# A change to a kernel

A Trainium2 kernel in raw Bass. Each change is traced through the code before it is run; then its result is given, and at the end why.

## The inputs

From the reference program:

~~~python
kernel_name = 'mk_rec_standalone_d1_rec_r8_0dc4d7'
~~~

The reference program's inputs, by name, type and shape:

~~~text
r_x_idx: int32 [2048, 26]
L0_rec_embed_table: float32 [26, 12500, 16]
L0_rec_w1_table: float32 [26, 12500]
L0_rec_w1_bias: float32 [1]
L0_rec_mlp_w1: float32 [416, 400]
L0_rec_mlp_b1: float32 [400]
L0_rec_mlp_w2: float32 [400, 400]
L0_rec_mlp_b2: float32 [400]
L0_rec_mlp_w3: float32 [400, 1]
L0_rec_mlp_b3: float32 [1]
L0_rec_cin_w0: float32 [128, 26, 26]
L0_rec_cin_w1: float32 [128, 128, 26]
L0_rec_cin_w2: float32 [128, 128, 26]
L0_rec_lin_w: float32 [384, 1]
L0_rec_lin_b: float32 [1]
~~~

## The kernel

This version passes the check below. Parts that the changes do not touch are left out, as marked.

~~~python
from contextlib import ExitStack
import numpy as np
import concourse.bass as bass
from concourse import mybir
F32 = mybir.dt.float32
F32R = mybir.dt.float32r
F16 = mybir.dt.float16
I32 = mybir.dt.int32
ALU = mybir.AluOpType
ACT = mybir.ActivationFunctionType
AX = mybir.AxisListType
P = 128
BANK = 512
QUAD = BANK // P
GROUPS = (9, 9, 8)
LOOKS = 4
FIRST_LOOK = 2
LATER = 2
EARLY = 18
PER_UNIT = 2
COLS = 98
WIDE = 26
SHARES = 4
def look_tables():
    rows = np.arange(P)[:, None] + P * np.arange(SHARES)[None, :]
    return rows.astype(np.float32), np.broadcast_to(np.arange(WIDE, dtype=np.float32), (P, WIDE))
def pair_tables(f_all, step, low, lin_row):
    first = [sum(GROUPS[:g]) for g in range(3)]
    within = [(first[g] + i, first[g] + j) for g in range(3) for i in range(GROUPS[g]) for j in range(i, GROUPS[g])]
    cross = [(first[g] + i, first[h] + j) for g, h in ((0, 1), (0, 2), (1, 2))
             for i in range(GROUPS[g]) for j in range(GROUPS[h])]
    nw = len(within)
    place = {p: n for n, p in enumerate(within)}
    columns = within + [None, cross[-1]] + cross[:-1] + [(x,) for x in range(f_all)]
    pick = np.zeros((P, 2, len(columns)), np.float32)
    for e in range(2):
        for c, pair in enumerate(columns):
            if pair is None:
                pick[f_all, e, c] = pick[low + f_all, e, c] = 1.0
            else:
                for x in pair:
                    pick[step * e + x, e, c] = 1.0
                    pick[low + step * e + x, e, c] = 1.0
    to_sq = np.zeros((P, 3, P), np.float32)
    for g in range(3):
# ... lines 46 to 71 left out
def deepfm_cin_kernel(nc, x_idx, rows, w1_bias, mlp_w1, mlp_b1, mlp_w2, mlp_b2, mlp_w3, mlp_b3,
                      cin_w0, cin_w1, cin_w2, lin_w, lin_b, out):
    N, F = x_idx.shape
    R = rows.shape[1]
    D = R - 1
    V = rows.shape[0] // F
    K = cin_w0.shape[0]
    H = mlp_w1.shape[1]
    T = N // P
    HALF = F // 2
    N1, N2, N3 = GROUPS
    F2, F3 = N1, N1 + N2
    NW = sum(n * (n + 1) // 2 for n in GROUPS)
    ROW1 = NW
    NROW = NW + 1
    ORD = [N1 * N1, N2 * N2, N3 * N3]
    X12, X13, X23 = N1 * N2, N1 * N3, N2 * N3
    NX_ = X12 + X13 + X23
    WO = [0, ORD[0], ORD[0] + ORD[1]]
    XO = sum(ORD)
    LINO = XO + NX_
    NCOL = LINO + F
    NC = 3
    LIN = 96
    CK = [P, P, LIN + F]
    NQ = 4
    NU = NQ * NC
    NX = 2
    NPROD = NX + NU
    RING = 3
    C8 = D // 2
    STEP = 32
    LO = 2 * STEP
    HR = H - 3 * P
    REST = LO + HR + 1
    HALF_P = P // 2
    LAST = V - COLS * (P - 1)
    YCOL = BANK - T
    assert COLS * P >= V > COLS * (P - 1) and WIDE * SHARES >= COLS and WIDE * R <= YCOL and K * F <= 2 * COLS * R
    assert K == P and F < STEP and 2 * LO == P and STEP * 3 + F <= NROW < P and NX_ - P - 1 == LIN and D == 16 and N % P == 0 and F == sum(GROUPS) and X12 <= P
    with ExitStack() as ctx:
        def sb(name, shape, dt=F32):
            return ctx.enter_context(nc.sbuf_tensor(name, shape, dt))
        def psum(name):
            return ctx.enter_context(nc.psum_tensor(name, [P, BANK], F32))
        def sem(name):
            return ctx.enter_context(nc.semaphore(name))
        BLOCKS = (("y12", 0, 0, WO[1], True, N2, N1, N2),
                  ("y12", 0, X12, XO + X12 + X13, True, N2, N1, N3),
                  ("y12", 1, X12 + X13, XO + X12, False, N1, N2, N3),
                  ("y13", 0, 0, WO[2], True, N3, N1, N3),
                  ("y13", 2, X13, XO, False, N1, N3, N2),
                  ("y23", 1, 0, WO[2], True, N3, N2, N3))
        pick_np, tables_np = pair_tables(F, STEP, LO, LIN)
        pick_dram = nc.inline_tensor(pick_np, name="pick_table").ap()
        tables_dram = nc.inline_tensor(tables_np, name="weight_tables").ap()
        idx_raw = sb("idx_raw", [P, T, F], I32)
        idx_wrap = sb("idx_wrap", [P, T, F])
        row_base = sb("row_base", [P, F], I32)
        row_ix = idx_raw
        EMB = 3
        emb = [sb(f"emb{t}", [P, F, R]) for t in range(EMB)]
        by_pos = sb("by_pos", [P, D, STEP])
# ... lines 135 to 155 left out
        o += 5
        share_row = tables[:, o:o + SHARES]
        o += SHARES
        place = tables[:, o:o + WIDE]
        w0 = room_a[:, 0:F * F].rearrange("p (f g) -> p f g", g=F)
        LW = COLS * R
        w1_space = sb("w1_space", [P, 2 * LW])
        w1 = w1_space[:, 0:K * F].rearrange("p (k f) -> p k f", f=F)
        m1_space = sb("m1_space", [P, 2 * LW])
        m1_raw = m1_space[:, 0:C8 * H].rearrange("p (c h) -> p c h", h=H)
        look_raw = [space[:, LW * i:LW * (i + 1)] for space in (w1_space, m1_space) for i in range(2)]
        look_hi = [sb(f"look_hi{i}", [P, LW], F32R) for i in range(LOOKS)]
        look_lo = [sb(f"look_lo{i}", [P, LW], F32R) for i in range(LOOKS)]
        look_step1 = sb("look_step1", [P, T, LOOKS])
        look_step2 = sb("look_step2", [P, T, LOOKS])
# ... lines 171 to 176 left out
        KEY_TILES = T - FIRST_LOOK - 1
        key_first = sb("key_first", [P, LOOKS, P], F16)
        key_row = w1_space[:, 0:KEY_TILES * LOOKS * P // 2].bitcast(F16).rearrange("p (t i n) -> p t i n", i=LOOKS, n=P)
        key_t = sb("key_t", [T * LOOKS, P], F16)
        one_hot = [sb(f"one_hot{b}", [P, SHARES, P], F32R) for b in range(2)]
        w2 = sb("w2", [P, K, F])
        lin = sb("lin", [P, 3])
        m_lin2 = sb("m_lin2", [P, F + 1])
        b_a = room_a[:, F * F:].rearrange("p (f g) -> p f g", g=F + 1)
        assert LINO + NCOL <= 3 * BANK
        ap_ = sums[:, 0:LINO]
        bp = sums[:, LINO:LINO + NCOL]
        y12 = m1_space[0:X12, 0:NX_]
        y13 = m1_space[0:X13, NX_:NX_ + X13 + X23]
        y23 = m1_space[0:X23, NX_ + X13 + X23:NX_ + X13 + 2 * X23]
        yl = m1_space[0:F, LW:LW + 2 * NX_]
        t_moved = sb("t_moved", [X12, 2, N3])
        t_own = sb("t_own", [X12, N3])
# ... lines 195 to 203 left out
        zt_lo = sb("zt_lo", [P, 3 * STEP + P], F32R)
        m1_hi = sb("m1_hi", [P, C8, H], F32R)
        m1_lo = sb("m1_lo", [P, C8 // 2, H], F32R)
        x_two = sb("x_two", [P, 4, P], F32R)
        m2_raw = w2_space[:, 0:4 * H].rearrange("p (c h) -> p c h", h=H)
        m2_hi = sb("m2_hi", [P, 3, H], F32R)
        m2_lo = sb("m2_lo", [P, 3, H], F32R)
        m2_rest = sb("m2_rest", [REST, H], F32R)
        w3_all = sb("w3_all", [P, H])
        h1 = sb("h1", [P, 3 * P + REST])
        h1t_hi = sb("h1t_hi", [P, 3, P], F32R)
        h1t_lo = sb("h1t_lo", [P, 3, P], F32R)
        h1t_rest = sb("h1t_rest", [REST, P], F32R)
        h2w3 = by_row[:].rearrange("p n w -> p (n w)")[:, 0:H]
        first_all = sb("first_all", [P, F])
        mlp_out = sb("mlp_out", [P, T])
        first = sb("first", [P, T])
        partial = sb("partial", [P, T])
        bias3 = sb("bias3", [P, 3])
        bias = sb("bias", [P, 1])
        y = sb("y", [P, T])
        ones = sb("ones", [P, 1])
        y_dram = [nc.dram_tensor(f"y{n}_scratch", (BLOCKS[n][5] * GROUPS[BLOCKS[n][1]] * BLOCKS[n][6] * BLOCKS[n][7],),
                                 F32).ap() for n in range(len(BLOCKS))]
        yl_dram = nc.dram_tensor("yl_scratch", (F, 2 * NX_), F32).ap()
        key_dram = nc.dram_tensor("key_scratch", (T * LOOKS, P), F16).ap()
        ps_s = [psum(f"ps_s{c}") for c in range(RING)]
        ps_t = psum("ps_t")
        ps_q = [psum("ps_q0"), psum("ps_q1")]
        ps_mlp = psum("ps_mlp")
        ps_y = psum("ps_y")
        idx0_in, idx_in, ix_step, ix_ready = sem("idx0_in"), sem("idx_in"), sem("ix_step"), sem("ix_ready")
        base_ready, tables_in, pick_in = sem("base_ready"), sem("tables_in"), sem("pick_in")
        m2_zeroed = sem("m2_zeroed")
        m1_zeroed, const_ready, moved_zeroed = sem("m1_zeroed"), sem("const_ready"), sem("moved_zeroed")
        w2_in, w1_in, w0_in = [sem(f"w2_in{h}") for h in range(2)], [sem(f"w1_in{h}") for h in range(2)], sem("w0_in")
        lin_in, m1_in, m2_in, small_in = sem("lin_in"), sem("m1_in"), sem("m2_in"), sem("small_in")
        m_done, m_copied, b_done, b_copied = sem("m_done"), sem("m_copied"), sem("b_done"), sem("b_copied")
        ap_ready, bp_ready = sem("ap_ready"), sem("bp_ready")
        t_copied = sem("t_copied")
        y_blocks, yl_block, s_blocks = sem("y_blocks"), sem("yl_block"), sem("s_blocks")
        y_copied, y_stored = sem("y_copied"), [sem(f"y_stored{n}") for n in range(7)]
        moved_in, t_in = [sem(f"moved_in{g}") for g in range(3)], sem("t_in")
        t_step, total_ready = sem("t_step"), sem("total_ready")
        by_row_done, by_row_copied = sem("by_row_done"), sem("by_row_copied")
        za_done, zlin_done = sem("za_done"), sem("zlin_done")
        zw_hi_ready, zw_lo_ready = sem("zw_hi_ready"), sem("zw_lo_ready")
        zt_hi_ready, zt_lo_ready = sem("zt_hi_ready"), sem("zt_lo_ready")
        m1_hi_ready, m2_hi_ready = sem("m1_hi_ready"), sem("m2_hi_ready")
        m1_lo_ready, m2_lo_ready, bias_ready = sem("m1_lo_ready"), sem("m2_lo_ready"), sem("bias_ready")
        look_zeroed, look_in, look_step = sem("look_zeroed"), [sem(f"look_in{i}") for i in range(LOOKS)], sem("look_step")
        look_hi_ready, look_lo_ready = sem("look_hi_ready"), sem("look_lo_ready")
        keys_out, keys_copied, keys_stored = sem("keys_out"), sem("keys_copied"), sem("keys_stored")
        keys_first_in, keys_in = sem("keys_first_in"), [sem(f"keys_in{b}") for b in range(2)]
        one_hot_ready, rows_out = sem("one_hot_ready"), sem("rows_out")
        look_masked, looked = sem("look_masked"), sem("looked")
        gathered = [sem(f"gathered{t}") for t in range(T)]
        gathered_late = sem("gathered_late")
        by_pos_ready = sem("by_pos_ready")
        filled = sem("filled")
        hi_ready = sem("hi_ready")
        lo_ready = sem("lo_ready")
        x32_ready = sem("x32_ready")
        quad_done, q_bank_free = sem("quad_done"), sem("q_bank_free")
        third_done, prod_ready, y_done = sem("third_done"), sem("prod_ready"), sem("y_done")
        tri_prod, tri_added, prod_added, folds = sem("tri_prod"), sem("tri_added"), sem("prod_added"), sem("folds")
        h1_zeroed = sem("h1_zeroed")
        h1_done, h1_ready, h1t_done = sem("h1_done"), sem("h1_ready"), sem("h1t_done")
        h1t_hi_ready, h1t_lo_ready = sem("h1t_hi_ready"), sem("h1t_lo_ready")
        h2_done, mlp_done, row_sums = sem("h2_done"), sem("mlp_done"), sem("row_sums")
        partial_ready, y_ready, out_stored = sem("partial_ready"), sem("y_ready"), sem("out_stored")
        def by_row_ps(n):
            return (ps_mlp, ps_y)[n // 4][:, n % 4 * P:(n % 4 + 1) * P]
        def x_no(t, h):
            return NPROD * t + h
        def s_no(t, u):
            return NPROD * t + NX + u
        def x_bank(t):
            return ps_s[(NU + 1) * t % RING]
        def s_bank(t, u):
            return ps_s[((NU + 1) * t + 1 + u) % RING]
        def looks(t):
            return LOOKS if FIRST_LOOK <= t < T else 0
        def look_no(t, i):
            return LOOKS * (t - FIRST_LOOK) + i
        def look_at(t, slot):
            n = LOOKS * t + slot - LATER
            return (FIRST_LOOK + n // LOOKS, n % LOOKS) if 0 <= n < look_no(T, 0) else None
        def looked_by(t):
            return min(max(LOOKS * t + 1 - LATER, 0), look_no(T, 0))
        LOOK_SPLIT = {3: 0, 5: 1, 7: 2, 9: 3}
        ROWS = {0: 0, 3: 1, 6: 2, 9: 3}
        KEYS = {4: 1, 6: 2, 9: 3}
        PICKED = {3: 0, 6: 1, 9: 2}
        CONSTS = 10
        WARM, WARM_FIRST, WARM_LAST = 8, 4, (4, 4)
        MOVES = [3 + 2, 2 + 2, 1 + 2]
        block = ctx.enter_context(nc.Block())
        def leave(eng, n):
            name, g, c0, col, ab, n_b, n_c, n_d = BLOCKS[n]
            n_a, here = GROUPS[g], {"y12": y12, "y13": y13, "y23": y23}[name]
            run = n_c * n_d
            order = [[run, n_a], [n_a * run, n_b]] if ab else [[run, n_b * n_a]]
            eng.dma_start(bass.AP(y_dram[n].tensor, y_dram[n].offset, order + [[1, run]]),
                          here[:, c0:c0 + run]).then_inc(y_stored[n], 16)
        def move(eng, n):
            name, g, c0, col, ab, n_b, n_c, n_d = BLOCKS[n]
            n_a = GROUPS[g]
            eng.wait_ge(y_stored[n], 16)
            eng.dma_start(moved[0:n_a * n_c, g, col:col + n_b * n_d].rearrange("p (b d) -> p b d", d=n_d),
                          bass.AP(y_dram[n].tensor, y_dram[n].offset,
                                  [[n_d, n_a * n_c], [n_a * n_c * n_d, n_b], [1, n_d]])).then_inc(moved_in[g], 16)
        def move_lin(eng, g, col, n, row, offset, st_a):
            n_a = GROUPS[g]
            eng.dma_start(moved[0:n_a * n_a, g, LINO + col:LINO + col + n],
                          bass.AP(yl_dram.tensor, yl_dram.offset + row * 2 * NX_ + offset,
                                  [[st_a, n_a], [2 * NX_, n_a], [1, n]])).then_inc(moved_in[g], 16)
        @block.sync
        def _(sp):
# ... lines 323 to 325 left out
            for h in range(2):
                ls = slice(HALF_P * h, HALF_P * (h + 1))
                sp.dma_start(w2[0:HALF_P, ls], cin_w2[0:HALF_P, ls]).then_inc(w2_in[h], 16)
            sp.wait_ge(w2_in[0], 16 * 2)
            for h in range(2):
                ls = slice(HALF_P * h, HALF_P * (h + 1))
                sp.dma_start(w1[0:HALF_P, ls], cin_w1[0:HALF_P, ls]).then_inc(w1_in[h], 16)
                if h == 0:
                    sp.wait_ge(m1_zeroed, 1)
                    by_step = mlp_w1.rearrange("(c e k) h -> e k c h", e=2, k=F)
                    for e in range(2):
                        sp.dma_start(m1_raw[STEP * e:STEP * e + F, :, :], by_step[e]).then_inc(m1_in, 16)
                    sp.dma_start(m1_raw[F:F + 1, C8 - 2, :], mlp_b1.rearrange("(o h) -> o h", o=1)).then_inc(m1_in, 16)
            sp.dma_start(w0, cin_w0).then_inc(w0_in, 16)
            sp.dma_start(tables[:], tables_dram).then_inc(tables_in, 16)
            sp.dma_start(pick[:].rearrange("p e c -> p (e c)").bitcast(F32), pick_dram).then_inc(pick_in, 16)
            for n, copies in enumerate((1, 1, 1, 2, 2, 3)):
# ... lines 343 to 352 left out
            W = 2 * NX_
# ... lines 354 to 366 left out
            for i in range(LOOKS):
                if i == 2:
                    sp.wait_ge(m2_zeroed, 1)
                    sp.dma_start(m2_raw[:, 0:3, :], mlp_w2[0:3 * P, :].rearrange("(c k) h -> k c h", k=P)).then_inc(m2_in, 16)
                    for r in (0, 32, LO):
                        sp.dma_start(m2_raw[r:r + HR, 3, :], mlp_w2[3 * P:H, :]).then_inc(m2_in, 16)
                    for r in (32, LO):
                        sp.dma_start(m2_raw[r + HR:r + HR + 1, 3, :], mlp_b2.rearrange("(o h) -> o h", o=1)).then_inc(m2_in, 16)
                    sp.wait_ge(look_zeroed, 2)
# ... lines 376 to 378 left out
                for r, r_end in ((0, 112), (112, P - 1)):
                    sp.dma_start(look_raw[i][r:r_end, :], rows[at + r * COLS:at + r_end * COLS, :].rearrange(
                        "(p c) r -> p (c r)", c=COLS)).then_inc(look_in[i], 16)
                sp.dma_start(look_raw[i][P - 1:P, 0:LAST * R], rows[at + (P - 1) * COLS:at + V, :].rearrange(
                    "(p c) r -> p (c r)", c=LAST)).then_inc(look_in[i], 16)
            sp.wait_ge(look_lo_ready, 2)
            o = FIRST_LOOK + 1
            for n, (a, b) in enumerate(((o, o + 2), (o + 2, T))):
# ... lines 387 to 393 left out
        def _(pool):
            pool.iota(row_base[:], pattern=[[V, F]], base=0, channel_multiplier=0).then_inc(base_ready, 1)
            SETUP_STEPS = {16: (m_done, 1), 22: (b_done, 1), 34: (s_blocks, 1), 41: (by_row_done, 1), 47: (za_done, 1)}
            for t in range(T):
# ... lines 398 to 402 left out
                for f in range(F - looks(t)):
                    if F * t + f in SETUP_STEPS:
                        signal, value = SETUP_STEPS[F * t + f]
                        pool.wait_ge(signal, value)
                    if t >= EMB - 1 and f and f % PER_UNIT == 0:
                        behind = s_no(t - EMB, NC + f // PER_UNIT - 1) if t >= EMB else s_no(0, f // PER_UNIT)
                        pool.wait_ge(hi_ready, behind + 1)
                    pool.indirect_dma_start(emb[t % EMB][:, f, :], None, rows,
                                            bass.IndirectOffsetOnAxis(row_ix[:, t, f:f + 1], 0)
                                            ).then_inc(gathered[t] if t < T - 1 or f < EARLY else gathered_late, 16)
        def within(mat, g, width):
            n, s = GROUPS[g], sum(GROUPS[:g])
            base = mat
            return bass.AP(base.tensor, base.offset + s * width + s, [list(base.ap)[0], [width, n], [1, n]])
        def across(mat, g, h, width, swapped=False):
            n, m = GROUPS[g], GROUPS[h]
            s, r = sum(GROUPS[:g]), sum(GROUPS[:h])
            off, st = (r * width + s, [[1, n], [width, m]]) if swapped else (s * width + r, [[width, n], [1, m]])
            return bass.AP(mat.tensor, mat.offset + off, [list(mat.ap)[0]] + st)
        ACROSS = ((0, 1, 0, X12), (0, 2, X12, X13), (1, 2, X12 + X13, X23))
        @block.scalar
        def _(act):
            for c in (2, 1, 0):
                act.dma_start(lin[:, c:c + 1], lin_w[c * K:(c + 1) * K, :]).then_inc(lin_in, 16)
            act.wait_ge(idx0_in, 16)
            for h in range(2):
                ls = slice(HALF_P * h, HALF_P * (h + 1))
                act.dma_start(w2[HALF_P:P, ls], cin_w2[HALF_P:P, ls]).then_inc(w2_in[h], 16)
            act.wait_ge(w2_in[0], 16 * 2)
            for h in range(2):
                ls = slice(HALF_P * h, HALF_P * (h + 1))
                act.dma_start(w1[HALF_P:P, ls], cin_w1[HALF_P:P, ls]).then_inc(w1_in[h], 16)
            act.wait_ge(lin_in, 16 * 3)
            act.activation(m_lin2[:, F:F + 1], lin[:, 1:2], ACT.Copy).then_inc(m_copied, 1)
            act.wait_ge(m_done, 1)
            act.activation(m_lin2[:, 0:F], ps_y[:, 0:F], ACT.Copy).then_inc(m_copied, 1)
            act.dma_start(w3_all[:], mlp_w3.rearrange("h o -> (o h)").partition_broadcast(P)).then_inc(small_in, 16)
            for c, v in enumerate((w1_bias, mlp_b3, lin_b)):
                act.dma_start(bias3[:, c:c + 1], v.partition_broadcast(P)).then_inc(small_in, 16)
            act.wait_ge(m1_in, 16 * 3)
            act.activation(m1_hi[0:LO], m1_raw[0:LO], ACT.Copy).then_inc(m1_hi_ready, 1)
            act.activation(m1_hi[LO:P], m1_raw[0:LO], ACT.Copy).then_inc(m1_hi_ready, 1)
            act.wait_ge(w0_in, 16)
            for g in range(3):
                act.activation(ap_[:, WO[g]:WO[g] + ORD[g]].rearrange("p (i j) -> p i j", j=GROUPS[g]),
                               within(w0, g, F), ACT.Copy).then_inc(ap_ready, 1)
            def sum_first(t):
                act.activation(first_all[:], emb[t % EMB][:, :, D], ACT.Copy,
                               accum_out=first[:, t:t + 1]).then_inc(row_sums, 1)
            def copy_last_early():
                act.wait_ge(gathered[T - 1], 16 * EARLY)
                act.wait_ge(looked, look_no(T - 1, LOOKS))
                for fs in (slice(0, EARLY), slice(F - LOOKS, F)):
                    act.activation(by_pos[:, :, fs], emb[(T - 1) % EMB][:, fs, 0:D].rearrange("p f d -> p d f"), ACT.Copy)
            def copy_last_late():
                fs = slice(EARLY, F - LOOKS)
                act.wait_ge(gathered_late, 16 * (F - LOOKS - EARLY))
                act.activation(by_pos[:, :, fs], emb[(T - 1) % EMB][:, fs, 0:D].rearrange("p f d -> p d f"),
                               ACT.Copy).then_inc(by_pos_ready, 2)
            def copy_by_position(t):
                act.wait_ge(gathered[t], 16 * (F - looks(t)))
                if looks(t):
                    act.wait_ge(looked, look_no(t, LOOKS))
                act.activation(by_pos[:, :, 0:F], emb[t % EMB][:, :, 0:D].rearrange("p f d -> p d f"),
                               ACT.Copy).then_inc(by_pos_ready, 2)
            def x_high(t, h):
                act.wait_ge(filled, x_no(t, NX))
                rs = slice(LO * h, LO * (h + 1))
                act.activation(xt[t % 2][rs, h], x_bank(t)[rs, :].rearrange("p (c n) -> p c n", c=4),
                               ACT.Copy).then_inc(hi_ready, 1)
            def x_full(t):
                act.wait_ge(lo_ready, x_no(t, NX))
                ps = x_bank(t)[:].rearrange("p (c n) -> p c n", c=4)
                act.activation(x32[t % 2][:], ps, ACT.Copy)
                act.activation(x_two[:], ps, ACT.Copy).then_inc(x32_ready, 1)
            def square(t, u):
                q, c = divmod(u, NC)
                ps, k = s_bank(t, u), (P, P, LIN)[c]
                act.wait_ge(filled, s_no(t, u) + 1)
                act.activation(z_hi[0:k, c, :], ps[0:k, :], ACT.Square)
                if c == 2:
                    act.activation(z_hi[LIN:LIN + F, c, :], ps[LIN:LIN + F, :], ACT.Copy)
                if c == 0 and not (t == T - 1 and u == 0):
                    if NQ * t + q >= 2:
                        act.wait_ge(prod_ready, NQ * t + q - 1)
                    act.activation(left[0:k, q % 2, :], ps[0:k, :], ACT.Square)
                act.activation(ps[0:k, :], ps[0:k, :], ACT.Square).then_inc(hi_ready, 1)
            def hidden1(t):
                act.wait_ge(h1_done, t + 1)
                if t == 0:
                    act.wait_ge(const_ready, CONSTS)
                act.activation(h1[:, 0:H], ps_mlp[:, 0:H], ACT.Relu)
                act.activation(h1[:, 3 * P + 32:3 * P + 96 - 32 + HR].rearrange("p (a b) -> p a b", b=HR)[:, 0:3:2, :],
                               ps_mlp[:, 3 * P:H].unsqueeze(1).to_broadcast([P, 2, HR]),
                               ACT.Relu).then_inc(h1_ready, 1)
            def hidden1_high(t):
                act.wait_ge(h1t_done, t + 1)
                act.activation(h1t_rest[:], ps_mlp[0:REST, 3 * P:BANK], ACT.Copy)
                act.activation(h1t_hi[:], ps_mlp[:, 0:3 * P].rearrange("p (c n) -> p c n", c=3),
                               ACT.Copy).then_inc(h1t_hi_ready, 1)
            def look_high(i):
                act.wait_ge(look_in[i], 48)
                act.activation(look_hi[i][:], look_raw[i][:], ACT.Copy).then_inc(look_hi_ready, 1)
            def second_high():
                act.wait_ge(m2_in, 16 * 6)
                act.activation(m2_hi[:], m2_raw[:, 0:3, :], ACT.Copy).then_inc(m2_hi_ready, 1)
                act.activation(m2_rest[:], m2_raw[0:REST, 3, :], ACT.Copy).then_inc(m2_hi_ready, 1)
            def tile(t):
                for u in range(NC, NU):
                    if u == NU - 2 and t + 1 < T - 1:
                        copy_by_position(t + 1)
                    square(t, u)
                    if u == NU - 1 and t + 1 == T - 1:
                        copy_last_early()
                        copy_last_late()
                    if t == 0 and u in LOOK_SPLIT:
                        look_high(LOOK_SPLIT[u])
                    if t == 0 and u == 8:
                        second_high()
                    if u == 5:
# ... lines 523 to 525 left out
            def start_tile(t):
                x_high(t, 0)
                x_high(t, 1)
                square(t, 0)
                x_full(t)
                square(t, 1)
                square(t, 2)
                sum_first(t)
# ... lines 534 to 545 left out
            act.wait_ge(y_blocks, 2)
            act.activation(y13, ps_y[0:X13, 0:X13 + X23], ACT.Copy).then_inc(y_copied, 1)
            act.activation(y23, ps_y[0:X23, X13 + X23:X13 + 2 * X23], ACT.Copy).then_inc(y_copied, 1)
            act.wait_ge(yl_block, 1)
            act.activation(yl, ps_s[2][0:F, 0:2 * NX_], ACT.Copy).then_inc(y_copied, 1)
            act.wait_ge(y_copied, 4)
            act.dma_start(yl_dram, yl).then_inc(y_stored[6], 16)
            act.activation(t_own[:], ps_y[0:X12, BANK - N3:BANK], ACT.Copy).then_inc(t_copied, 1)
            act.wait_ge(keys_out, 1)
            act.activation(key_t[:], ps_s[0][0:T * LOOKS, 0:P], ACT.Copy).then_inc(keys_copied, 1)
# ... lines 556 to 591 left out
        def _(dve):
            dve.wait_ge(base_ready, 1)
            for n, ts in enumerate((slice(0, 1), slice(1, T))):
                dve.wait_ge(idx_in if n else idx0_in, 16)
                dve.tensor_scalar(idx_wrap[:, ts], idx_raw[:, ts], 0.0, float(V), ALU.is_lt,
# ... lines 597 to 601 left out
                dve.scalar_tensor_tensor(row_ix[:, ts], idx_wrap[:, ts], 0.0,
                                         row_base[:].unsqueeze(1).to_broadcast([P, ts.stop - ts.start, F]),
                                         ALU.max, ALU.add).then_inc(ix_ready, 1)
            MAGIC = 12582912.0
            look_base = row_base[:, F - LOOKS:F].unsqueeze(1).to_broadcast([P, T, LOOKS])
            dve.wait_ge(ix_ready, 2)
            dve.tensor_tensor(look_v[:], row_ix[:, :, F - LOOKS:F], look_base, ALU.subtract).then_inc(look_step, 1)
            dve.wait_ge(look_step, 1)
            dve.tensor_scalar(look_step1[:], look_v[:], 1.0 / COLS, (0.5 - COLS / 2) / COLS, ALU.mult,
                              ALU.add).then_inc(look_step, 1)
            dve.wait_ge(look_step, 2)
            dve.tensor_scalar(look_step2[:], look_step1[:], MAGIC, None, ALU.add).then_inc(look_step, 1)
            dve.wait_ge(look_step, 3)
            dve.tensor_scalar(look_row[:], look_step2[:], -MAGIC, None, ALU.add).then_inc(look_step, 1)
            dve.wait_ge(look_step, 4)
            dve.scalar_tensor_tensor(look_col[:], look_row[:], -float(COLS), look_v[:], ALU.mult,
                                     ALU.add).then_inc(look_step, 1)
            dve.wait_ge(look_step, 5)
            dve.tensor_scalar(look_step1[:], look_col[:], 1.0 / WIDE, (0.5 - WIDE / 2) / WIDE, ALU.mult,
                              ALU.add).then_inc(look_step, 1)
            dve.wait_ge(look_step, 6)
            dve.tensor_scalar(look_step2[:], look_step1[:], MAGIC, None, ALU.add).then_inc(look_step, 1)
            dve.wait_ge(look_step, 7)
            dve.tensor_scalar(look_share[:], look_step2[:], -MAGIC, None, ALU.add).then_inc(look_step, 1)
            dve.wait_ge(look_step, 8)
            dve.scalar_tensor_tensor(look_key[:], look_share[:], float(P), look_row[:], ALU.mult,
                                     ALU.add).then_inc(look_step, 1)
            dve.scalar_tensor_tensor(look_place[:], look_share[:], -float(WIDE), look_col[:], ALU.mult,
                                     ALU.add).then_inc(look_step, 1)
            dve.memset(m1_raw[0:LO], 0.0).then_inc(m1_zeroed, 1)
            dve.memset(ones[:], 1.0).then_inc(const_ready, 1)
            dve.memset(by_pos[:, :, F:F + 1], 1.0).then_inc(const_ready, 1)
            dve.memset(by_pos[:, :, F + 1:STEP], 0.0).then_inc(const_ready, 1)
            dve.memset(h1[:, 3 * P + HR:], 0.0).then_inc(h1_zeroed, 1)
            dve.wait_ge(h1_zeroed, 1)
            for r in (32, LO):
                c = 3 * P + r + HR
                dve.memset(h1[:, c:c + 1], 1.0).then_inc(const_ready, 1)
            dve.memset(t_pad[:], 0.0).then_inc(const_ready, 1)
            dve.memset(zw_hi[:].bitcast(F32), 0.0).then_inc(const_ready, 1)
            dve.memset(zt_hi[:].bitcast(F32), 0.0).then_inc(const_ready, 1)
            dve.memset(zw_lo[:].bitcast(F32), 0.0).then_inc(const_ready, 1)
            dve.memset(zt_lo[:].bitcast(F32), 0.0).then_inc(const_ready, 1)
            dve.wait_ge(m_done, 1)
            dve.memset(moved, 0.0).then_inc(moved_zeroed, 1)
            dve.wait_ge(m1_hi_ready, 1)
            dve.tensor_tensor(m1_lo[0:LO], m1_raw[0:LO, 0:C8:2, :], m1_hi[0:LO, 0:C8:2, :].bitcast(F32),
                              ALU.subtract).then_inc(m1_lo_ready, 1)
            dve.wait_ge(m1_hi_ready, 2)
            dve.tensor_tensor(m1_lo[LO:P], m1_raw[0:LO, 1:C8:2, :], m1_hi[0:LO, 1:C8:2, :].bitcast(F32),
                              ALU.subtract).then_inc(m1_lo_ready, 1)
            dve.wait_ge(w0_in, 16)
            for g, h, c, n in ACROSS:
                dve.tensor_tensor(ap_[:, XO + c:XO + c + n].rearrange("p (i j) -> p i j", j=GROUPS[h]),
                                  across(w0, g, h, F), across(w0, g, h, F, True), ALU.add).then_inc(ap_ready, 1)
            dve.wait_ge(small_in, 16 * 4)
            dve.tensor_reduce(bias[:], bias3[:], AX.X, ALU.add).then_inc(bias_ready, 1)
            def x_low(t, h):
                dve.wait_ge(hi_ready, x_no(t, h) + 1)
                rs, to = slice(LO * h, LO * (h + 1)), slice(LO * (1 - h), LO * (2 - h))
                dve.tensor_tensor(xt[t % 2][to, h], x_bank(t)[rs, :].rearrange("p (c n) -> p c n", c=4),
                                  xt[t % 2][rs, h].bitcast(F32), ALU.subtract).then_inc(lo_ready, 1)
            def z_low(t, u):
                k = CK[u % NC]
                dve.wait_ge(hi_ready, s_no(t, u) + 1)
                ps = s_bank(t, u)[0:k, :]
                z = dve.tensor_tensor(z_lo[0:k, u % NC, :], ps, z_hi[0:k, u % NC, :].bitcast(F32), ALU.subtract)
                if t == T - 1 and u == 0:
                    dve.wait_ge(prod_ready, NQ * t - 1)
                    dve.tensor_scalar(left[0:k, 0, :], ps, 1.0, None, ALU.mult).then_inc(lo_ready, 1)
                else:
                    z.then_inc(lo_ready, 1)
            def times_left(t, q):
                dve.wait_ge(quad_done, NQ * t + q + 1)
                ps = ps_q[q % 2][0:NROW, :]
                dve.tensor_tensor(ps if q else acc[0][0:NROW, :], ps, left[0:NROW, q % 2, :],
                                  ALU.mult).then_inc(prod_ready, 1)
                if q == 0:
                    dve.nop().then_inc(q_bank_free, 1)
            def sum_of(q):
                return acc[q % 2] if q < NQ - 1 else prod_sum
            def add_product(t, q):
                dve.wait_ge(prod_ready, NQ * t + q + 1)
                if q == 3:
                    dve.wait_ge(tri_added, t + 1)
                    dve.wait_ge(q_bank_free, NQ * t + q)
                    if t:
                        dve.wait_ge(folds, t)
                dve.tensor_tensor(sum_of(q)[0:NROW, :], ps_q[q % 2][0:NROW, :], acc[(q - 1) % 2][0:NROW, :],
                                  ALU.add).then_inc(q_bank_free, 1)
            def times_third(t):
                dve.wait_ge(third_done, t + 1)
                dve.tensor_tensor(ps_t[0:NROW, :], ps_t[0:NROW, :], x32[t % 2][0:NROW].rearrange("p c n -> p (c n)"),
                                  ALU.mult).then_inc(tri_prod, 1)
            def add_third(t):
                s = acc[(NQ - 2) % 2][0:NROW, :]
                dve.wait_ge(tri_prod, t + 1)
                dve.wait_ge(q_bank_free, NQ * t + NQ - 1)
                dve.tensor_tensor(s, ps_t[0:NROW, :], s, ALU.add).then_inc(tri_added, 1)
            def fold(t):
                dve.wait_ge(q_bank_free, NQ * t + NQ)
                if t:
                    dve.wait_ge(y_done, t)
                dve.tensor_reduce(folded[0:NROW, :], prod_sum[0:NROW, :].rearrange("p (j n) -> p n j", j=QUAD), AX.X,
                                  ALU.add).then_inc(folds, 1)
            def hidden1_low(t):
                dve.wait_ge(h1t_hi_ready, t + 1)
                dve.tensor_tensor(h1t_rest[0:HR], ps_mlp[0:HR, 3 * P:BANK], h1t_rest[0:HR].bitcast(F32),
                                  ALU.subtract)
                dve.tensor_tensor(h1t_lo[:], ps_mlp[:, 0:3 * P].rearrange("p (c n) -> p c n", c=3),
                                  h1t_hi[:].bitcast(F32), ALU.subtract).then_inc(h1t_lo_ready, 1)
            def hidden2(t):
                dve.wait_ge(h2_done, t + 1)
                dve.scalar_tensor_tensor(h2w3, ps_mlp[:, 0:H], 0.0, w3_all[:], ALU.max, ALU.mult,
                                         accum_out=mlp_out[:, t:t + 1]).then_inc(mlp_done, 1)
            def tile(t):
                for u in range(NC, NU):
# ... lines 719 to 721 left out
                    z_low(t, u)
                    if u == NU - 1 and t + 1 < T - 1:
                        x_low(t + 1, 0)
                    if u % NC == 2 and q:
                        add_product(t, q)
                    if u == 7:
                        hidden1_low(t)
                    if t == 0 and u - 2 in LOOK_SPLIT:
                        look_low(LOOK_SPLIT[u - 2])
                    if t == 0 and u == 10:
                        second_low()
                    if u in PICKED and look_at(t, PICKED[u]):
                        pick_row(*look_at(t, PICKED[u]))
                    if u in KEYS and look_at(t, KEYS[u]):
                        keys_to_one_hot(*look_at(t, KEYS[u]))
            def start_last():
# ... lines 738 to 747 left out
                z_low(t, 2)
                fold(t - 1)
            def start_tile(t):
                if look_at(t - 1, LOOKS - 1):
                    pick_row(*look_at(t - 1, LOOKS - 1))
                x_low(t, 1)
                z_low(t, 0)
                if look_at(t, 0):
                    keys_to_one_hot(*look_at(t, 0))
                z_low(t, 1)
                times_third(t - 1)
                add_third(t - 1)
                times_left(t - 1, NQ - 1)
                z_low(t, 2)
                hidden2(t - 1)
                add_product(t - 1, NQ - 1)
                fold(t - 1)
            def second_low():
                dve.wait_ge(m2_hi_ready, 2)
                dve.tensor_tensor(m2_lo[:], m2_raw[:, 0:3, :], m2_hi[:].bitcast(F32), ALU.subtract).then_inc(m2_lo_ready, 1)
                dve.tensor_tensor(m2_rest[32:32 + HR + 1], m2_raw[32:32 + HR + 1, 3, :],
                                  m2_rest[32:32 + HR + 1].bitcast(F32), ALU.subtract).then_inc(m2_lo_ready, 1)
            def look_low(i):
                dve.wait_ge(look_hi_ready, i + 1)
                dve.tensor_tensor(look_lo[i][:], look_raw[i][:], look_hi[i][:].bitcast(F32),
                                  ALU.subtract).then_inc(look_lo_ready, 1)
            def keys_to_one_hot(t, i):
                if i == 0 and t == FIRST_LOOK:
                    dve.wait_ge(keys_first_in, 16)
                elif i == 0 and t in (FIRST_LOOK + 1, FIRST_LOOK + 3):
                    dve.wait_ge(keys_in[(t - FIRST_LOOK) // 2], 16)
                n = look_no(t, i)
                keys = key_first[:, i:i + 1, :] if t == FIRST_LOOK else key_row[:, t - FIRST_LOOK - 1, i:i + 1, :]
                if n >= 2:
                    dve.wait_ge(rows_out, n - 1)
                dve.tensor_tensor(one_hot[n % 2][:], keys.to_broadcast([P, SHARES, P]),
                                  share_row.unsqueeze(2).to_broadcast([P, SHARES, P]),
                                  ALU.is_equal).then_inc(one_hot_ready, 1)
            def pick_row(t, i):
                n = look_no(t, i)
                dve.wait_ge(rows_out, n + 1)
                if t >= EMB:
                    dve.wait_ge(by_pos_ready, 2 * (t - EMB + 1))
                    dve.wait_ge(row_sums, t - EMB + 1)
                by_place = ps_y[:, 0:WIDE * R].rearrange("p (c r) -> p c r", r=R)
                dve.scalar_tensor_tensor(by_place, place.unsqueeze(2).to_broadcast([P, WIDE, R]),
                                         look_place[:, t, i:i + 1], by_place, ALU.is_equal,
                                         ALU.mult).then_inc(look_masked, 1)
                dve.wait_ge(look_masked, n + 1)
                dve.tensor_reduce(emb[t % EMB][:, F - LOOKS + i, :], by_place.rearrange("p c r -> p r c"), AX.X,
                                  ALU.add).then_inc(looked, 1)
            dve.wait_ge(b_copied, 2)
            for g, h, c, n in ACROSS:
                dve.tensor_tensor(bp[:, XO + c:XO + c + n].rearrange("p (i j) -> p i j", j=GROUPS[h]),
                                  across(b_a, g, h, F + 1), across(b_a, g, h, F + 1, True),
                                  ALU.add).then_inc(bp_ready, 1)
            for space in (w1_space, m1_space):
                dve.memset(space[96:P, :].rearrange("p (i w) -> p i w", w=LW)[:, :, LAST * R:LW],
                           0.0).then_inc(look_zeroed, 1)
            dve.wait_ge(s_blocks, 1)
            for g, ps in enumerate((ps_q[0], ps_q[1], ps_t)):
                dve.wait_ge(moved_in[g], 16 * MOVES[g])
# ... lines 810 to 820 left out
            for c, k in ((1, P), (2, LIN)):
                dve.scalar_tensor_tensor(zw_lo[0:k, c, 0:NROW], by_row_ps(c + 3)[0:k, 0:NROW], 0.5,
                                         zw_hi[0:k, c, 0:NROW].bitcast(F32), ALU.mult,
                                         ALU.subtract).then_inc(zw_lo_ready, 1)
            dve.wait_ge(zt_hi_ready, 1)
            dve.scalar_tensor_tensor(zt_lo[0:X12, 3 * STEP + F3:3 * STEP + F], t_pad[:, LIN + F3:LIN + F], 0.5,
                                     zt_hi[0:X12, 3 * STEP + F3:3 * STEP + F].bitcast(F32), ALU.mult,
                                     ALU.subtract).then_inc(zt_lo_ready, 1)
            dve.wait_ge(zw_hi_ready, 3)
            dve.tensor_tensor(zw_lo[LIN:LIN + F, 2, 0:NW], ps_q[0][LIN:LIN + F, 0:NW],
                              zw_hi[LIN:LIN + F, 2, 0:NW].bitcast(F32), ALU.subtract).then_inc(zw_lo_ready, 1)
            z_low(0, 0)
            z_low(0, 1)
            dve.wait_ge(zw_hi_ready, 4)
            dve.tensor_tensor(zw_lo[:, 0, 0:NROW], ps_t[:, 0:NROW], zw_hi[:, 0, 0:NROW].bitcast(F32),
                              ALU.subtract).then_inc(zw_lo_ready, 1)
            z_low(0, 2)
            dve.memset(m2_raw[0:96, 3, :], 0.0).then_inc(m2_zeroed, 1)
# ... lines 839 to 859 left out
            dve.wait_ge(y_done, T)
            dve.tensor_tensor(y[:], ps_y[:, YCOL:YCOL + T], partial[:], ALU.add).then_inc(y_ready, 1)
        @block.tensor
        def _(pe):
# ... lines 864 to 866 left out
            for g in range(F):
                mm = pe.matmul(ps_y[:, g:g + 1], w2[:, :, g], lin[:, 2:3], start=True, stop=True)
            mm.then_inc(m_done, 1)
            pe.wait_ge(m_copied, 2)
# ... lines 871 to 875 left out
            mm.then_inc(b_done, 1)
            pe.wait_ge(tables_in, 16)
            pe.wait_ge(look_step, 10)
            pe.transpose(ps_s[0][0:T * LOOKS, 0:P], look_key[:].rearrange("p t i -> p (t i)"), ident).then_inc(keys_out, 1)
# ... lines 880 to 882 left out
            def swapped(mat, c, n, m):
                return mat[:, c:c + n * m].rearrange("p (a b) -> p b a", b=m)
            pe.matmul(ps_mlp[0:X12, 0:NX_], ap_[:, X1:X2], bp[:, X1:XE], start=True, stop=False)
            pe.matmul(ps_mlp[0:X12, X12:NX_], bp[:, X1:X2], ap_[:, X2:XE], start=False, stop=True).then_inc(y_blocks, 1)
            pe.matmul(ps_y[0:X13, 0:X13], ap_[:, X2:X3], bp[:, X2:X3], start=True, stop=True)
            y13_23 = ps_y[0:X13, X13:X13 + X23].rearrange("p (d b) -> p d b", b=N2)
            pe.matmul(y13_23, ap_[:, X2:X3], swapped(bp, X3, N2, N3), start=True, stop=False)
            pe.matmul(y13_23, bp[:, X2:X3], swapped(ap_, X3, N2, N3), start=False, stop=True)
            pe.matmul(ps_y[0:X23, X13 + X23:X13 + 2 * X23], ap_[:, X3:XE], bp[:, X3:XE], start=True, stop=True)
            pe.matmul(ps_y[0:X12, BANK - N3:BANK], ap_[:, X1:X2], bp[:, LINO + F3:NCOL],
                      start=True, stop=True).then_inc(y_blocks, 1)
            pe.matmul(ps_s[2][0:F, 0:NX_], bp[:, LINO:NCOL], ap_[:, X1:XE], start=True, stop=True)
# ... lines 895 to 899 left out
            for g, ps in enumerate((ps_q[0], ps_q[1], ps_t)):
                ws = slice(WO[g], WO[g] + ORD[g])
                pe.matmul(ps[0:ORD[g], 0:NCOL], ap_[:, ws], bp[:], start=True, stop=False)
                mm = pe.matmul(ps[0:ORD[g], XO:LINO], bp[:, ws], ap_[:, XO:LINO], start=False, stop=True)
# ... lines 904 to 906 left out
            def wait_for_bank(t, n):
                t0, n0 = divmod((NU + 1) * t + n - RING, NU + 1)
                if t0 >= 0:
                    pe.wait_ge(lo_ready, NPROD * t0 + NX + n0)
            def x_all(t):
                wait_for_bank(t, 0)
                pe.wait_ge(by_pos_ready, 2 * (t + 1))
                for c in range(4):
                    mm = pe.transpose(x_bank(t)[:, c * P:(c + 1) * P],
                                      by_pos[:, 4 * c:4 * c + 4, :].rearrange("p d f -> p (d f)"), ident)
                mm.then_inc(filled, NX)
            def picked(t, u):
                q, c = divmod(u, NC)
                h, e = divmod(q, 2)
                wait_for_bank(t, 1 + u)
                if u == RING - 1:
                    pe.wait_ge(x32_ready, t + 1)
                if c == 0:
                    pe.wait_ge(lo_ready, x_no(t, h) + 1)
                pe.matmul(s_bank(t, u)[0:CK[c], :], pick[:, e, c * P:c * P + CK[c]], xt[t % 2][:, h],
                          start=True, stop=True).then_inc(filled, 1)
            def main(t, u):
# ... lines 929 to 940 left out
                if c == 1:
                    if q == 0 and t:
                        pe.wait_ge(tri_added, t)
                    w = slice(STEP * (3 - q), STEP * (3 - q) + P)
                    pe.matmul(ps_t[:], zt_hi[:, w], lo_x, start=(q == 0), stop=False)
                    pe.matmul(ps_t[:], zt_lo[:, w], hi_x, start=False, stop=False)
# ... lines 947 to 951 left out
            def sum_products(t):
                if looked_by(t + 1):
                    pe.wait_ge(looked, looked_by(t + 1))
                pe.wait_ge(folds, t + 1)
                pe.matmul(ps_y[:, YCOL + t:YCOL + t + 1], folded[0:NROW, :], ones[0:NROW, :],
                          start=True, stop=True).then_inc(y_done, 1)
            def sum_last():
                t = T - 1
                pe.wait_ge(looked, look_no(T - 1, LOOKS))
                parts = ((acc[(NQ - 2) % 2], NROW, q_bank_free, NQ * T - 1), (acc[1], NROW, tri_added, T),
                         (prod_sum, NROW, prod_ready, NQ * T))
                for n, (mat, k, signal, value) in enumerate(parts):
                    pe.wait_ge(signal, value)
                    for j in range(QUAD):
                        mm = pe.matmul(ps_y[:, YCOL + t:YCOL + t + 1], mat[0:k, j * P:(j + 1) * P], ones[0:k, :],
                                       start=(n == 0 and j == 0), stop=(n == 2 and j == QUAD - 1))
                mm.then_inc(y_done, 1)
            def keep_warm(ps, times):
                for n in range(times):
                    pe.matmul(ps[:, 0:H], m1_hi[:, 0, 0:P], m1_hi[:, 1, :], start=True, stop=True)
            def hidden1_whole(t):
                if t:
                    pe.wait_ge(mlp_done, t)
                x = xt[t % 2]
                pe.wait_ge(lo_ready, x_no(t, 1) + 1)
                for c in range(C8):
                    pe.matmul(ps_mlp[:, 0:H], x[:, c % 2, c // 2, :], m1_hi[:, c, :], start=(c == 0), stop=False)
            def hidden1(t):
                if t == 0:
                    pe.wait_ge(m1_lo_ready, 2)
                if t < T - 1:
                    hidden1_whole(t)
                pe.wait_ge(x32_ready, t + 1)
                for c in range(C8 // 2):
                    mm = pe.matmul(ps_mlp[:, 0:H], x_two[:, c, :], m1_lo[:, c, :], start=False,
                                   stop=(c == C8 // 2 - 1))
                mm.then_inc(h1_done, 1)
            def hidden1_transposed(t):
                pe.wait_ge(h1_ready, t + 1)
                for c, k in ((0, P), (1, P), (2, P), (3, REST)):
                    mm = pe.transpose(ps_mlp[0:k, c * P:(c + 1) * P], h1[:, c * P:c * P + k], ident)
                mm.then_inc(h1t_done, 1)
            def hidden2(t):
                if t == 0:
                    pe.wait_ge(m2_hi_ready, 2)
                    pe.wait_ge(m2_lo_ready, 2)
                pe.wait_ge(h1t_lo_ready, t + 1)
                for c in range(3):
                    pe.matmul(ps_mlp[:, 0:H], h1t_lo[:, c, :], m2_hi[:, c, :], start=(c == 0), stop=False)
                    pe.matmul(ps_mlp[:, 0:H], h1t_hi[:, c, :], m2_lo[:, c, :], start=False, stop=False)
                    pe.matmul(ps_mlp[:, 0:H], h1t_hi[:, c, :], m2_hi[:, c, :], start=False, stop=False)
                mm = pe.matmul(ps_mlp[:, 0:H], h1t_rest[:], m2_rest[:], start=False, stop=True)
                mm.then_inc(h2_done, 1)
            def look_rows(t, i):
                n = look_no(t, i)
                if n < LOOKS:
                    pe.wait_ge(look_lo_ready, i + 1)
                if n:
                    pe.wait_ge(looked, n)
                pe.wait_ge(one_hot_ready, n + 1)
                for j in range(SHARES):
                    ws = slice(j * WIDE * R, min((j + 1) * WIDE, COLS) * R)
# ... lines 1014 to 1090 left out
def kernel(**inputs):
# ... lines 1092 to 1105 left out
    args = [nc.dram_tensor(k, a.shape, mybir.dt.from_np(a.dtype), kind="ExternalInput").ap() for k, a in arrays.items()]
    out = nc.dram_tensor("out", (arrays["x_idx"].shape[0], 1), F32, kind="ExternalOutput").ap()
# ... lines 1108 to 1110 left out
~~~

## The check

Each version is built for the chip and then run in the instruction-level simulator with its race detector on. The run must end, and the outputs must be finite and agree with the reference within bounds. A version can fail by a data race, a semaphore race, a deadlock, NaN or inf, wrong values, a read of memory that it has not written, or a refusal by the build. The simulator fills memory that was never written with NaN and refuses most reads of bytes that still belong to an earlier tile.

## Change 1, to the kernel above

~~~diff
--- before.py
+++ after.py
@@ -16,6 +16,7 @@
 LOOKS = 4
 FIRST_LOOK = 2
 LATER = 2
+PIECES = 4
 EARLY = 18
 PER_UNIT = 2
 COLS = 98
@@ -107,7 +108,7 @@
     HALF_P = P // 2
     LAST = V - COLS * (P - 1)
     YCOL = BANK - T
-    assert COLS * P >= V > COLS * (P - 1) and WIDE * SHARES >= COLS and WIDE * R <= YCOL and K * F <= 2 * COLS * R
+    assert COLS * P >= V > COLS * (P - 1) and WIDE * SHARES >= COLS and WIDE * R + SHARES <= YCOL and K * F <= 2 * COLS * R
     assert K == P and F < STEP and 2 * LO == P and STEP * 3 + F <= NROW < P and NX_ - P - 1 == LIN and D == 16 and N % P == 0 and F == sum(GROUPS) and X12 <= P
     with ExitStack() as ctx:
         def sb(name, shape, dt=F32):
@@ -232,6 +233,7 @@
         ps_q = [psum("ps_q0"), psum("ps_q1")]
         ps_mlp = psum("ps_mlp")
         ps_y = psum("ps_y")
+        share_ps = ps_y[:, WIDE * R:WIDE * R + SHARES]
         idx0_in, idx_in, ix_step, ix_ready = sem("idx0_in"), sem("idx_in"), sem("ix_step"), sem("ix_ready")
         base_ready, tables_in, pick_in = sem("base_ready"), sem("tables_in"), sem("pick_in")
         m2_zeroed = sem("m2_zeroed")
@@ -256,6 +258,7 @@
         keys_out, keys_copied, keys_stored = sem("keys_out"), sem("keys_copied"), sem("keys_stored")
         keys_first_in, keys_in = sem("keys_first_in"), [sem(f"keys_in{b}") for b in range(2)]
         one_hot_ready, rows_out = sem("one_hot_ready"), sem("rows_out")
+        shares_ready = sem("shares_ready")
         look_masked, looked = sem("look_masked"), sem("looked")
         gathered = [sem(f"gathered{t}") for t in range(T)]
         gathered_late = sem("gathered_late")
@@ -442,6 +445,8 @@
             act.wait_ge(m1_in, 16 * 3)
             act.activation(m1_hi[0:LO], m1_raw[0:LO], ACT.Copy).then_inc(m1_hi_ready, 1)
             act.activation(m1_hi[LO:P], m1_raw[0:LO], ACT.Copy).then_inc(m1_hi_ready, 1)
+            act.wait_ge(tables_in, 16)
+            act.activation(share_ps, share_row, ACT.Copy).then_inc(shares_ready, 1)
             act.wait_ge(w0_in, 16)
             for g in range(3):
                 act.activation(ap_[:, WO[g]:WO[g] + ORD[g]].rearrange("p (i j) -> p i j", j=GROUPS[g]),
@@ -645,11 +650,15 @@
             dve.wait_ge(m_done, 1)
             dve.memset(moved, 0.0).then_inc(moved_zeroed, 1)
             dve.wait_ge(m1_hi_ready, 1)
-            dve.tensor_tensor(m1_lo[0:LO], m1_raw[0:LO, 0:C8:2, :], m1_hi[0:LO, 0:C8:2, :].bitcast(F32),
-                              ALU.subtract).then_inc(m1_lo_ready, 1)
+            for c in range(C8 // 2):
+                low = dve.tensor_tensor(m1_lo[0:LO, c], m1_raw[0:LO, 2 * c, :], m1_hi[0:LO, 2 * c, :].bitcast(F32),
+                                        ALU.subtract)
+            low.then_inc(m1_lo_ready, 1)
             dve.wait_ge(m1_hi_ready, 2)
-            dve.tensor_tensor(m1_lo[LO:P], m1_raw[0:LO, 1:C8:2, :], m1_hi[0:LO, 1:C8:2, :].bitcast(F32),
-                              ALU.subtract).then_inc(m1_lo_ready, 1)
+            for c in range(C8 // 2):
+                low = dve.tensor_tensor(m1_lo[LO:P, c], m1_raw[0:LO, 2 * c + 1, :],
+                                        m1_hi[0:LO, 2 * c + 1, :].bitcast(F32), ALU.subtract)
+            low.then_inc(m1_lo_ready, 1)
             dve.wait_ge(w0_in, 16)
             for g, h, c, n in ACROSS:
                 dve.tensor_tensor(ap_[:, XO + c:XO + c + n].rearrange("p (i j) -> p i j", j=GROUPS[h]),
@@ -769,19 +778,24 @@
                                   m2_rest[32:32 + HR + 1].bitcast(F32), ALU.subtract).then_inc(m2_lo_ready, 1)
             def look_low(i):
                 dve.wait_ge(look_hi_ready, i + 1)
-                dve.tensor_tensor(look_lo[i][:], look_raw[i][:], look_hi[i][:].bitcast(F32),
-                                  ALU.subtract).then_inc(look_lo_ready, 1)
+                for p in range(PIECES):
+                    cs = slice(LW * p // PIECES, LW * (p + 1) // PIECES)
+                    low = dve.tensor_tensor(look_lo[i][:, cs], look_raw[i][:, cs], look_hi[i][:, cs].bitcast(F32),
+                                            ALU.subtract)
+                low.then_inc(look_lo_ready, 1)
             def keys_to_one_hot(t, i):
                 if i == 0 and t == FIRST_LOOK:
                     dve.wait_ge(keys_first_in, 16)
                 elif i == 0 and t in (FIRST_LOOK + 1, FIRST_LOOK + 3):
                     dve.wait_ge(keys_in[(t - FIRST_LOOK) // 2], 16)
                 n = look_no(t, i)
+                if n == 0:
+                    dve.wait_ge(shares_ready, 1)
                 keys = key_first[:, i:i + 1, :] if t == FIRST_LOOK else key_row[:, t - FIRST_LOOK - 1, i:i + 1, :]
                 if n >= 2:
                     dve.wait_ge(rows_out, n - 1)
                 dve.tensor_tensor(one_hot[n % 2][:], keys.to_broadcast([P, SHARES, P]),
-                                  share_row.unsqueeze(2).to_broadcast([P, SHARES, P]),
+                                  share_ps.unsqueeze(2).to_broadcast([P, SHARES, P]),
                                   ALU.is_equal).then_inc(one_hot_ready, 1)
             def pick_row(t, i):
                 n = look_no(t, i)
~~~

### Trace

1. The hunks in order.
 - `PIECES = 4`: a new constant.
 - Assert: now `WIDE * R + SHARES <= YCOL`.
 - `share_ps = ps_y[:, WIDE * R:WIDE * R + SHARES]`: four columns of bank `ps_y`.
 - `shares_ready`: a new semaphore.
 - ScalarE: waits `tables_in`, copies `share_row` to `share_ps`, increments.
 - `m1_lo`: two subtractions become two loops of four.
 - `look_low`: one subtraction becomes four column pieces.
 - `keys_to_one_hot`: waits `shares_ready` at n == 0 and reads `share_ps` in place of `share_row`.

2. Shapes of the split subtractions. D = 16, so C8 = 8 and each `m1_lo` loop runs c = 0..3. It writes `m1_lo[.., c]` from `2 * c` or `2 * c + 1`, the same elements as the strides `0:C8:2` and `1:C8:2`. R = 17 and LW = 98*17 = 1666. The pieces end at 416, 833, 1249 and 1666, contiguous and complete. One increment sits on the last piece. VectorE is a strict FIFO and the counts 2 and i+1 are unchanged. Nothing reads a piece on VectorE itself. These hunks close.

3. Columns. WIDE*R = 442, so `share_ps` is 442..445. Does a printed writer land there? `by_row_ps(4)` and `(5)` cover 0..255, the y blocks end at 72+144 = 216, the `BANK - N3` block is 504..511, m uses 0..25, picked rows use 0..441, and sums start at YCOL = 512-T, which the assert keeps at or above 446. No printed write overlaps. A `start=True` matmul clears written-bits over the bank but not data, as the Trainium skill's PSUM page states, so the share numbers persist.

4. Operands. ScalarE writes fp32 to PSUM, which is allowed. The one-hot instruction has `keys` in SBUF and `share_ps` in PSUM, so only one PSUM tensor input. Legal.

5. Waiting. Can the earlier `tables_in` wait deadlock? SP starts the tables right after `w0`. Its `m1_zeroed` wait is met by a VectorE memset that precedes `dve.wait_ge(m_done, 1)`, and its `w2_in` wait by DMAs from SP and ScalarE already issued. ScalarE needed `w0_in` at the same place anyway. `shares_ready` is raised in setup, long before n = 0. No cycle.

6. The setup write's bank. Does TensorE touch `ps_y` while ScalarE writes `share_ps`? The m matmuls are finished (`m_done`). The next matmuls, ending in `b_done`, are left out, so their bank is unknown. The printed y blocks read all of `ap_`, and ScalarE's `ap_` copies follow the share copy. The waits there are in omitted lines, though the data dependency needs them. No fault shown here.

7. Now the new VectorE read of `ps_y` during tiles. Before, `keys_to_one_hot` touched only SBUF and could run beside any TensorE write. Does it now overlap `look_rows`? By hand: tile 0 slots 2 and 3 are n = 0 and 1. In tile 1, slots 0..3 are n = 2..5. VectorE order at tile 1: `start_tile` does `pick_row` n=1, then keys n=2; u=3 pick n=2; u=4 keys n=3; u=6 pick 3, keys 4; u=9 pick 4, keys 5. So pick n always precedes keys n+1, and pick n waits `rows_out` n+1. Rows n+1 wait `one_hot_ready` n+2. Hence row matmuls never run beside a keys read. This pair is ordered both ways.

8. The other TensorE writer of `ps_y` is `sum_products(t)`: a matmul to `ps_y[:, YCOL + t:YCOL + t + 1]` after `looked_by(t + 1)` and `folds` t+1. For t = 0, `looked_by(1)` = 4+1-2 = 3, so it is released once pick n=2 has incremented `looked` to 3 at u=3 of tile 1. The design placed it between pick n=2 and rows n=3, when VectorE used not to touch the bank: the next VectorE access was pick n=3, held by `rows_out`.

9. What holds VectorE after that release? At u=4 it does `z_low(1, 4)`, then keys n=3, which waits only `rows_out` >= 2 (rows n=1) and now reads `ps_y`. No wait names `y_done`; only `fold` waits `y_done`, one tile later. So the matmul and the read are both released by pick n=2.

10. Could `z_low(1, 4)` order it indirectly? It waits `hi_ready` from `square`, which waits `filled` of `picked(1, 4)`. That would order the sum only if TensorE issued it before `picked(1, 4)`. That matmul's bank wait is `wait_for_bank(1, 5)`, which needs only `z_low(1, 1)`, so the three-bank ring lets it go ahead, while the sum must wait for the pick after `z_low(1, 3)`. Putting the sum first would stall the ring. Its actual position in the TensorE loop is left out, as are three lines of VectorE's `tile`. In `start_tile`, `times_left` comes just before `z_low(t, 2)`; the same pattern would put the next one at u=5, after the keys of u=4.

11. A middle tile repeats it: t = 2 gives `looked_by(3)` = 11, released by pick n=10 at u=3 of tile 3, with keys n=11 at u=4. At the end, `sum_last` waits all picks, after the last keys, so it is clear.

12. Consequence of an overlap: different columns, but the same bank and partitions. The PSUM page says a TensorE write and a VectorE read collide per bank and quadrant, even on disjoint columns. `YCOL + t` and 442..445 share the bank in all quadrants.

13. Weighing. Splits, operands, columns and waits hold. The serious finding is that keys n+1 read `ps_y` with no printed wait on the `sum_products` matmul released by the same pick. An unseen TensorE order, with the sum ahead of `picked(t, 4)`, would order them. The forecast is a PSUM bank conflict, first possible in tile 1; a pass remains possible through that unseen order.

Verdict before the run: it fails with a data race (chance of passing: 40 in 100).

### Result

The version failed with a data race.

~~~text
PsumBankConflict: PSUM bank conflict (core 0): PE WRITE(ps_y) and the earlier DVE READ(ps_y) both use PSUM bank 7, partitions 0-31, and nothing orders them: the earlier instruction is DVE instruction #119 and engine PE is only synchronized with DVE instructions through #117.
Prior Instruction I-2715 : DVE TensorTensor wait:S[rows_out]>=2 out=[dt.float32r@one_hot1_set:[[512, 128], [1, 512]]] in=[dt.float16@key_first_set+384:[[512, 128], [0, 4], [1, 128]], dt.float32@ps_y_set+442:[[512, 128], [1, 4], [0, 128]]] op=AluOpType.is_equal  update:S[one_hot_ready]++1
Current Instruction I-4373 :  PE Matmult wait:S[folds]>=1 out=[dt.float32@ps_y_set+496:[[512, 128], [1, 1]]] in=[dt.float32@ones_set:[[1, 127], [1, 1]], dt.float32@room_a_set+1024:[[1378, 127], [1, 128]]] start_tensor_calc=True stop_tensor_calc=True tile_size=(128, 128) tile_position=(0, 0)  update:S[y_done]++1
~~~

## Trying a fix

Step 9 found it. DVE #119 is keys n = 3 (`rows_out` >= 2, columns from 442); I-4373 is `sum_products(0)` writing column 496, ordered only through #117. TensorE must count that read in `one_hot_ready` before the sum, as the next row matmuls already do.

~~~diff
--- before.py
+++ after.py
@@ -967,4 +967,5 @@
                 if looked_by(t + 1):
                     pe.wait_ge(looked, looked_by(t + 1))
+                    pe.wait_ge(one_hot_ready, min(looked_by(t + 1) + 1, look_no(T, 0)))
                 pe.wait_ge(folds, t + 1)
                 pe.matmul(ps_y[:, YCOL + t:YCOL + t + 1], folded[0:NROW, :], ones[0:NROW, :],
~~~

The sum of tile 0 now waits for count 4, after keys n = 3; the cap of 56 avoids a count that never comes. The next keys follow a pick held by `rows_out`, likely behind the sum. Deadlock needs the sum ahead of `picked(1, 4)`, but the message shows keys n = 3 already run before it. Left-out TensorE order in later tiles, or a conflict not yet reached, remains the risk. Chance of passing: 86 in 100.

The patched version passed the check.

The run confirms that the patched version passes; it was not run on a chip. The patch cures the fault for each `sum_products`, and gives up the overlap of that sum with the keys read before it. "TensorE must count that read" is too strong, since a `y_done` wait before the read would order the pair too, if the left-out TensorE order lets the sum come before anything that needs that read. "Likely behind the sum" guesses at left-out lines. No other printed place needs mending.

## Why change 1 failed

By the message and the Trainium skill's PSUM page, a TensorE write and a VectorE read in one bank and quadrant collide even at disjoint columns. Before the change `keys_to_one_hot` read `share_row` in SBUF, and the next printed VectorE access to the bank was a pick held by `rows_out`. By that page a chip would be harmed if the two overlap in time, with `PSUM_COLLISION` and mostly wrong reads (not run).

The trace in hindsight. The forecast was right. Steps 8 and 9 decided it, naming the reported pair.

Step 9 errs in "only `fold` waits `y_done`": the kernel's tail also has `dve.wait_ge(y_done, T)`, too late to help.

Step 6 errs in "The printed y blocks read all of `ap_`": they read X1 to XE, 81 + 72 + 72 = 225 of 451 columns, none of those that ScalarE's `within` copies fill. Its ordering argument therefore fails; the rest of that step leans on left-out waits.

Step 10 left TensorE's order open and guessed the place of `times_left`. The message settles that order for tile 1: it names the read as the earlier of the pair with nothing ordering them, while a sum issued ahead of `picked(1, 4)` would have been ordered before the read. The patched version depends on this, since its sum waits for that read, and its pass agrees.

To carry over. When an operand moves from SBUF into unused columns of a PSUM bank, recheck every access by another engine to that bank and its quadrants against each new access, because waits placed for the bank's old users need not cover the new one.
